# A change to a kernel

A Trainium2 kernel in Tile for eight cores. Each change is traced through the code before it is run; then its result is given, and at the end why.

## The kernel

This version passes the check below.

~~~python
import ml_dtypes
import numpy as np
import concourse.bass as bass
import concourse.tile as tile
from concourse import mybir
BF = mybir.dt.bfloat16
F16 = mybir.dt.float16
F32 = mybir.dt.float32
I32 = mybir.dt.int32
ALU = mybir.AluOpType
ACTF = mybir.ActivationFunctionType
AX = mybir.AxisListType
CAPS = (48, 64)
SERVED = 32
GROUPS = [list(range(8))]
CORES = ("core_a", "core_b", "hbm")
def input_shard_spec():
    return {
        "x": (CORES, None, None),
    }
def _quaternion_table():
    left = [[(0, 1), (1, -1), (2, -1), (3, -1)],
            [(1, 1), (0, 1), (3, -1), (2, 1)],
            [(2, 1), (3, 1), (0, 1), (1, -1)],
            [(3, 1), (2, -1), (1, 1), (0, 1)]]
    right = [[(0, 1), (1, -1), (2, -1), (3, -1)],
             [(1, 1), (0, 1), (3, 1), (2, -1)],
             [(2, 1), (3, -1), (0, 1), (1, 1)],
             [(3, 1), (2, 1), (1, -1), (0, 1)]]
    conj = [1, -1, -1, -1]
    t = np.zeros((13, 2, 37), np.float32)
    for jj in range(2):
        for i in range(4):
            for a in range(4):
                q, s = left[i][a]
                t[q, jj, i * 4 + a] = s
        for jt in range(2):
            for a in range(4):
                q, s = right[a][2 * jt + jj]
                t[8 + q, jj, 16 + jt * 4 + a] = s * conj[q]
        t[12, jj, 24] = 1
        for r in range(8):
            t[r, jj, 25 + r] = 1
        for r in range(4):
            t[8 + r, jj, 33 + r] = 1
    return t.reshape(13, 74).astype(ml_dtypes.bfloat16)
def _serve_overflow(tc, ins, sb, ps, xr, oh, pos, over, rev, ones, ident, res):
    nc = tc.nc
    w1, b1, w2, b2 = (ins["L0_ffn_" + n] for n in ("w1", "b1", "w2", "b2"))
    w1v = w1.rearrange("e (k p) f -> p e k f", p=128)
    n_ = SERVED
    loose = dict(channel_multiplier=0, allow_small_or_imprecise_dtypes=True)
    lim = sb.tile([128, 2, 8], F32, name="o_lim")
    for t in range(2):
        nc.gpsimd.iota(lim[:, t, :], [[256, 8]], base=CAPS[t], **loose)
    slot = sb.tile([128, n_], F32, name="o_slot")
    nc.gpsimd.iota(slot[:], [[1, n_]], base=0, **loose)
    steps = sb.tile([1, 8, 8], F32, name="o_steps")
    nc.gpsimd.iota(steps[:], [[0, 8], [n_, 8]], base=0, **loose)
    base = sb.tile([1, 8], F32, name="o_base")
    nc.gpsimd.iota(base[:], [[256, 8]], base=CAPS[0], **loose)
    for t in range(2):
        nc.vector.scalar_tensor_tensor(lim[:, t, :], lim[:, t, :], pos[:, t:t + 1], oh[:, t, :],
                                       op0=ALU.is_le, op1=ALU.mult)
    beyond = sb.tile([128, 2], F32, name="o_beyond")
    nc.vector.reduce_max(beyond[:], lim[:], axis=AX.X)
    posx = sb.tile([128, 2], F32, name="o_posx")
    nc.vector.scalar_tensor_tensor(posx[:], pos[:], 1.0, beyond[:], op0=ALU.add, op1=ALU.mult)
    nc.vector.tensor_scalar_add(posx[:], posx[:], -1.0)
    ov = sb.tile([1, 8], F32, name="o_ov")
    nc.vector.tensor_tensor(ov[:], over[:, 0, :], over[:, 1, :], op=ALU.max)
    rem = sb.tile([1, 8], F32, name="o_rem")
    nc.vector.tensor_scalar_add(rem[:], over[:, 1, :], float(CAPS[1] - CAPS[0]))
    nc.vector.scalar_tensor_tensor(rem[:], ov[:], 0.0, rem[:], op0=ALU.is_gt, op1=ALU.mult)
    nc.vector.tensor_tensor(steps[:], rem[:].unsqueeze(2).to_broadcast([1, 8, 8]), steps[:], op=ALU.is_gt)
    n_steps = sb.tile([1, 1], F32, name="o_n")
    nc.vector.reduce_sum(n_steps[:], steps[:].rearrange("p e i -> p (e i)"), axis=AX.X)
    n_int = sb.tile([1, 1], I32, name="o_ni")
    nc.vector.tensor_copy(n_int[:], n_steps[:])
    top = sb.tile([1, 1], F32, name="o_top")
    hit = sb.tile([1, 8], F32, name="o_hit")
    mine = sb.tile([1, 8], F32, name="o_mine")
    eid = sb.tile([1, 1], I32, name="o_eid")
    off = sb.tile([1, 8], F32, name="o_off8")
    offb = sb.tile([1, 1], BF, name="o_offb")
    offs = sb.tile([128, 1], F32, name="o_off")
    posd = sb.tile([128, 2], F32, name="o_posd")
    go = sb.tile([128, 2, n_], BF, name="o_g")
    got = sb.tile([n_, 2, 128], BF, name="o_gt")
    xg = sb.tile([128, 2, n_], BF, name="o_xg")
    a1 = [sb.tile([128, 2, 512], BF, name=f"o_w1{i}") for i in range(4)]
    a2 = sb.tile([128, 8, 256], BF, name="o_w2")
    c1 = sb.tile([16, 128], BF, name="o_b1r")
    c2 = sb.tile([1, 256], BF, name="o_b2r")
    bias = sb.tile([128, 16], F32, name="o_b1")
    sig = sb.tile([128, 8, n_], BF, name="o_sg")
    h = sb.tile([128, 8, n_], BF, name="o_h")
    ysb = sb.tile([n_, 256], BF, name="o_y")
    count = nc.values_load(n_int[0:1, 0:1], min_val=0, max_val=64)
    with tc.For_i(0, count) as _:
        nc.vector.reduce_max(top[:], rem[:], axis=AX.X)
        nc.vector.scalar_tensor_tensor(hit[:], rem[:], top[:], rev[0:1, 0, :], op0=ALU.is_ge, op1=ALU.mult)
        nc.vector.reduce_max(top[:], hit[:], axis=AX.X)
        nc.vector.tensor_scalar(eid[:], top[:], -1.0, 8.0, op0=ALU.mult, op1=ALU.add)
        nc.vector.tensor_scalar(mine[:], rev[0:1, 0, :], top[:], None, op0=ALU.is_equal)
        nc.vector.tensor_tensor(off[:], mine[:], base[:], op=ALU.mult)
        nc.vector.reduce_max(offb[:], off[:], axis=AX.X)
        nc.vector.scalar_tensor_tensor(rem[:], mine[:], float(-n_), rem[:], op0=ALU.mult, op1=ALU.add)
        nc.vector.scalar_tensor_tensor(base[:], mine[:], float(n_), base[:], op0=ALU.mult, op1=ALU.add)
        e = nc.values_load(eid[0:1, 0:1], engines=[mybir.EngineType.SP], min_val=0, max_val=7)
        for q in range(2):
            for i in (1, 0):
                f0 = i * 1024 + q * 512
                nc.sync.dma_start(a1[2 * q + i][:], w1v[:, bass.ds(e, 1), :, f0:f0 + 512])
            if q == 0:
                nc.sync.dma_start(c1[:], b1[bass.ds(e, 1), :].rearrange("o (j p) -> (o j) p", p=128))
                nc.sync.dma_start(c2[:], b2[bass.ds(e, 1), :])
        nc.sync.dma_start(a2[:], w2[bass.ds(e, 1), :, :].rearrange("o (j p) d -> p (o j) d", p=128))
        op_ = ps.tile([128, 1], F32, tag="b", name="o_op")
        nc.tensor.matmul(op_[:], ones[0:1, 0:128], offb[:], start=True, stop=True)
        nc.vector.tensor_copy(offs[:], op_[:])
        nc.vector.tensor_scalar(posd[:], posx[:], offs[:], None, op0=ALU.subtract)
        for t in range(2):
            nc.vector.tensor_scalar(go[:, t, :], slot[:], posd[:, t:t + 1], None, op0=ALU.is_equal)
        xp = ps.tile([128, 2, n_], F32, tag="b", name="o_xp")
        for d in range(2):
            for t in range(2):
                nc.tensor.matmul(xp[:, d, :], xr[:, t, d * 128:(d + 1) * 128], go[:, t, :],
                                 start=(d == 0 and t == 0), stop=(d == 1 and t == 1))
        nc.vector.tensor_copy(xg[:], xp[:])
        gp = ps.tile([n_, 2, 128], BF, tag="b", name="o_gp")
        for t in range(2):
            nc.tensor.transpose(gp[:, t, :], go[:, t, :], ident[:])
        nc.scalar.copy(got[:], gp[:])
        bp = ps.tile([128, 16], F32, tag="b", name="o_bp")
        nc.tensor.matmul(bp[:], c1[:], ident[0:16, 0:16], start=True, stop=True)
        nc.vector.tensor_copy(bias[:], bp[:])
        for q in range(2):
            hp = ps.tile([128, 4, 2, n_], F32, tag="b", name="o_hp")
            for j in range(4):
                for i in (1, 0):
                    for d in range(2):
                        nc.tensor.matmul(hp[:, j, i, :], a1[2 * q + i][:, d, j * 128:(j + 1) * 128],
                                         xg[:, d, :], start=(j == 0 and i == 1 and d == 0),
                                         stop=(j == 3 and i == 0 and d == 1))
            for j in range(4):
                k = 4 * q + j
                nc.scalar.activation(sig[:, k, :], hp[:, j, 1, :], ACTF.Sigmoid, bias=bias[:, 8 + k:9 + k])
            for j in range(4):
                k = 4 * q + j
                nc.vector.scalar_tensor_tensor(h[:, k, :], hp[:, j, 0, :], bias[:, k:k + 1], sig[:, k, :],
                                               op0=ALU.add, op1=ALU.mult)
        yp = ps.tile([n_, 256], F32, tag="b", name="o_yp")
        nc.tensor.matmul(yp[:], ones[0:1, 0:n_], c2[:], start=True, stop=False)
        for j in range(8):
            nc.tensor.matmul(yp[:], h[:, j, :], a2[:, j, :], start=False, stop=(j == 7))
        nc.scalar.copy(ysb[:], yp[:])
        rp = ps.tile([128, 2, 256], F32, tag="b", name="o_rp")
        for t in range(2):
            nc.tensor.matmul(rp[:, t, :], got[:, t, :], ysb[:], start=(t == 0), stop=(t == 1))
        nc.vector.tensor_tensor(res[:], rp[:], res[:], op=ALU.add)
def kernel(tc, ins, outs):
    nc = tc.nc
    ins = {k: v[tuple(slice(None) for _ in v.shape)] for k, v in ins.items()}
    x, out = ins["x"], outs[0][:, :, :]
    cond, qr, gate = ins["cond_256"], ins["L0_cond_q_right"], ins["L0_cond_spectral_gate"]
    rw, rb = ins["L0_ffn_router_w"], ins["L0_ffn_router_b"]
    w1, b1, w2, b2 = (ins["L0_ffn_" + n] for n in ("w1", "b1", "w2", "b2"))
    pid = nc.sync.partition_id()
    table = nc.inline_tensor(_quaternion_table(), name="quat_table")
    with (
        tc.sbuf_pool(name="sb", bufs=1) as sb,
        tc.sbuf_pool(name="hp", bufs=4) as hp,
        tc.psum_pool(name="ps", bufs=4) as ps,
        tc.psum_pool(name="psy", bufs=1) as psy,
        tc.manual_schedule(),
    ):
        gs = sb.tile([13, 64], BF, name="gs")
        nc.gpsimd.dma_start(gs[12:13, :], gate.rearrange("a b c d -> (a b c) d"))
        rwt = sb.tile([128, 4, 8], BF, name="rwt")
        rwv = rw.rearrange("(i c) e -> c i e", c=64)
        nc.gpsimd.dma_start(rwt[64:128], rwv)
        st = sb.tile([13, 2, 37], BF, name="st")
        nc.scalar.dma_start(st[:], table[:, :].rearrange("r (j c) -> r j c", j=2))
        nc.sync.dma_start(gs[0:8, :], cond[:, :])
        nc.sync.dma_start(gs[8:12, :], qr[:, :])
        xn = sb.tile([128, 2, 256], BF, name="xn")
        nc.scalar.dma_start(xn[:], x[0].rearrange("(p two) d -> p two d", two=2))
        nc.sync.dma_start(rwt[0:64], rwv)
        rbt = sb.tile([1, 8], BF, name="rbt")
        nc.sync.dma_start(rbt[:], rb.unsqueeze(0))
        nc.scalar.preload_act_table(ACTF.Sigmoid)
        w1t = sb.tile([128, 2, 2048], BF, name="w1t")
        w1v = w1.rearrange("e (k p) f -> p e k f", p=128)
        for k in range(2):
            nc.sync.dma_start(w1t[:, k, :], w1v[:, bass.ds(pid, 1), k, :])
        b1r = sb.tile([16, 128], BF, name="b1r")
        nc.sync.dma_start(b1r[:], b1[bass.ds(pid, 1), :].rearrange("o (j p) -> (o j) p", p=128))
        b2r = sb.tile([1, 256], BF, name="b2r")
        nc.sync.dma_start(b2r[:], b2[bass.ds(pid, 1), :])
        w2t = sb.tile([128, 8, 256], BF, name="w2t")
        nc.sync.dma_start(w2t[:], w2[bass.ds(pid, 1), :, :].rearrange("o (j p) d -> p (o j) d", p=128))
        ident = sb.tile([128, 128], BF, name="ident")
        nc.gpsimd.memset(ident[:], 1.0)
        nc.gpsimd.affine_select(
            out=ident[:], in_=ident[:], compare_op=ALU.is_equal, fill=0.0, base=0,
            pattern=[[1, 128]], channel_multiplier=-1,
        )
        tri = sb.tile([128, 128], BF, name="tri")
        nc.gpsimd.memset(tri[:], 1.0)
        nc.gpsimd.affine_select(
            out=tri[:], in_=tri[:], compare_op=ALU.is_gt, fill=0.0, base=0,
            pattern=[[1, 128]], channel_multiplier=-1,
        )
        rev = sb.tile([128, 2, 8], F32, name="rev")
        nc.gpsimd.iota(rev[:], [[0, 2], [-1, 8]], base=8, channel_multiplier=0,
                       allow_small_or_imprecise_dtypes=True)
        erow = sb.tile([1, 2, 8], BF, name="erow")
        nc.gpsimd.iota(erow[:], [[0, 2], [256, 8]], base=0, channel_multiplier=0,
                       allow_small_or_imprecise_dtypes=True)
        wtab = sb.tile([128, 512], F16, name="wtab")
        nc.gpsimd.iota(wtab[:], [[16, 4], [256, 8], [1, 16]], base=0, channel_multiplier=0,
                       allow_small_or_imprecise_dtypes=True)
        res = sb.tile([128, 2, 256], F32, name="res")
        ones = sb.tile([128, 512], BF, name="ones")
        nc.vector.memset(ones[:], 1.0)
        caps = sb.tile([1, 2, 8], F32, name="caps")
        nc.vector.memset(caps[:, 0, :], float(CAPS[0]))
        nc.vector.memset(caps[:, 1, :], float(CAPS[1]))
        half = sb.tile([128, 2], F32, name="half")
        nc.vector.memset(half[:], -0.5)
        i2 = sb.tile([128, 64], BF, name="i2")
        nc.vector.tensor_add(i2[:], ident[:, 0:64], ident[:, 64:128])
        yb = [psy.tile([128, 512], F32, name=f"yb{i}") for i in range(4)]
        def keep_warm(n, cols=512):
            for _ in range(n):
                nc.tensor.matmul(yb[3][:, 0:cols], ones[:, 0:128], ones[:, 0:cols], start=True, stop=True)
        keep_warm(4)
        keep_warm(1, 256)
        qp = ps.tile([128, 37], F32, tag="b", name="qp")
        nc.tensor.matmul(qp[0:64, :], gs[:], st[:, 0, :], start=True, stop=True)
        nc.tensor.matmul(qp[64:128, :], gs[:], st[:, 1, :], start=True, stop=True)
        keep_warm(1)
        keep_warm(1, 384)
        xt = sb.tile([128, 2, 2, 128], BF, name="xt")
        xtp = ps.tile([128, 2, 2, 128], BF, tag="b", name="xtp")
        for t in range(2):
            for d in range(2):
                nc.tensor.transpose(xtp[:, d, t, :], xn[:, t, d * 128:(d + 1) * 128], ident[:])
        q = sb.tile([128, 37], F32, name="q")
        nc.vector.tensor_copy(q[:], qp[:])
        sq = sb.tile([128, 12], F32, name="sq")
        nrm = sb.tile([128, 2], F32, name="nrm")
        for i, (a, b) in enumerate(((25, 33), (33, 37))):
            nc.vector.tensor_tensor_reduce(sq[:, a - 25:b - 25], q[:, a:b], q[:, a:b], 1.0, 1e-8,
                                           ALU.mult, ALU.add, nrm[:, i:i + 1])
        rs = sb.tile([128, 2], F32, name="rs")
        nc.gpsimd.tensor_tensor(rs[:], nrm[:], half[:], op=ALU.pow)
        pm = sb.tile([128, 2, 4, 4], F32, name="pm")
        nc.vector.tensor_tensor(
            pm[:],
            q[:, 0:16].rearrange("p (i a) -> p i a", i=4).unsqueeze(1).to_broadcast([128, 2, 4, 4]),
            q[:, 16:24].rearrange("p (t a) -> p t a", t=2).unsqueeze(2).to_broadcast([128, 2, 4, 4]),
            op=ALU.mult,
        )
        m = sb.tile([128, 2, 4], F32, name="m")
        nc.vector.reduce_sum(m[:], pm[:], axis=AX.X)
        rot = sb.tile([128, 8, 64], BF, name="rot")
        mf = m[:].rearrange("p t i -> p (t i)")
        nc.gpsimd.tensor_tensor(
            rot[:, 0:6, :], mf[:, 0:6].unsqueeze(2).to_broadcast([128, 6, 64]),
            i2[:].unsqueeze(1).to_broadcast([128, 6, 64]), op=ALU.mult)
        for c in range(6, 8):
            nc.scalar.activation(rot[:, c, :], i2[:], ACTF.Copy, scale=mf[:, c:c + 1])
        nc.scalar.copy(xt[:], xtp[:])
        wp = sb.tile([128, 2, 8, 4], F32, name="wp")
        nc.vector.tensor_tensor(
            wp[:],
            rwt[:].rearrange("p i e -> p e i").unsqueeze(1).to_broadcast([128, 2, 8, 4]),
            m[:].unsqueeze(2).to_broadcast([128, 2, 8, 4]),
            op=ALU.mult,
        )
        wr = sb.tile([128, 2, 8], F32, name="wr")
        nc.vector.reduce_sum(wr[:], wp[:], axis=AX.X)
        scg = sb.tile([128, 1], F32, name="scg")
        nc.vector.tensor_scalar(scg[:], rs[:, 0:1], rs[:, 1:2], q[:, 24:25], op0=ALU.mult, op1=ALU.mult)
        xts = sb.tile([128, 2, 2, 128], BF, name="xts")
        nc.scalar.activation(xts[:], xtp[:], ACTF.Copy, scale=scg[:])
        wrh = sb.tile([128, 2, 2, 8], BF, name="wrh")
        nc.vector.tensor_scalar(wrh[:, 0], wr[:], scg[:], None, op0=ALU.mult)
        nc.vector.scalar_tensor_tensor(wrh[:, 1], wr[:], scg[:], wrh[:, 0], op0=ALU.mult,
                                       op1=ALU.subtract)
        rotv = rot[:].rearrange("p (t i) c -> p t (i c)", t=2)
        keep_warm(2, 256)
        lg = ps.tile([128, 2, 8], F32, tag="b", name="lg")
        nc.tensor.matmul(lg[:, 0, :], ones[0:1, 0:128], rbt[:], start=True, stop=False)
        nc.tensor.matmul(lg[:, 1, :], ones[0:1, 0:128], rbt[:], start=False, stop=False)
        for h in range(2):
            for t in range(2):
                for d in range(2):
                    nc.tensor.matmul(lg[:, t, :], xt[:, d, t, :], wrh[:, h, d, :],
                                     start=False, stop=(t == 1 and d == 1 and h == 1))
        rk = ps.tile([128, 2, 8], F32, tag="b", name="rk")
        nc.tensor.matmul(rk[:].rearrange("p t e -> p (t e)"), ones[0:1, 0:128],
                         erow[:].rearrange("p t e -> p (t e)"), start=True, stop=False)
        xr = sb.tile([128, 2, 256], BF, name="xr")
        for t in range(2):
            xrp = ps.tile([128, 256], F32, tag="b", name="xrp")
            for d in range(2):
                nc.tensor.matmul(xrp[:], xts[:, d, t, :], rotv[:, d, :], start=(d == 0), stop=(d == 1))
            nc.scalar.copy(xr[:, t, :], xrp[:])
        keep_warm(1)
        mx = sb.tile([128, 2], F32, name="mx")
        nc.vector.reduce_max(mx[:], lg[:], axis=AX.X)
        hit = sb.tile([128, 2, 8], F32, name="hit")
        for t in range(2):
            nc.vector.scalar_tensor_tensor(hit[:, t, :], lg[:, t, :], mx[:, t:t + 1], rev[:, t, :],
                                           op0=ALU.is_ge, op1=ALU.mult)
        first = sb.tile([128, 2], F32, name="first")
        nc.vector.reduce_max(first[:], hit[:], axis=AX.X)
        oh = sb.tile([128, 2, 8], BF, name="oh")
        nc.vector.tensor_tensor(oh[:], rev[:], first[:].unsqueeze(2).to_broadcast([128, 2, 8]),
                                op=ALU.is_equal)
        nc.tensor.matmul(rk[:].rearrange("p t e -> p (t e)"), tri[:],
                         oh[:].rearrange("p t e -> p (t e)"), start=False, stop=False)
        nc.tensor.matmul(rk[:, 1, :], ones[:, 0:128], oh[:, 0, :], start=False, stop=True)
        cnt = ps.tile([1, 2, 8], F32, tag="b", name="cnt")
        for c, t in ((0, 0), (1, 0), (1, 1)):
            nc.tensor.matmul(cnt[:, c, :], ones[:, 0:1], oh[:, t, :], start=(c == 0), stop=(t == 1))
        keep_warm(2)
        sel = sb.tile([128, 2, 8], F32, name="sel")
        nc.vector.tensor_tensor(sel[:], rk[:], oh[:], op=ALU.mult)
        pos = sb.tile([128, 2], F32, name="pos")
        nc.vector.reduce_sum(pos[:], sel[:], axis=AX.X)
        g = sb.tile([128, 2, 512], BF, name="g")
        for t, c0, c1 in ((0, 0, 384), (1, 0, 384), (1, 384, 512)):
            nc.vector.tensor_scalar(g[:, t, c0:c1], wtab[:, c0:c1], pos[:, t:t + 1], None,
                                    op0=ALU.is_equal)
        over = sb.tile([1, 2, 8], F32, name="over")
        nc.vector.tensor_tensor(over[:], cnt[:], caps[:], op=ALU.subtract)
        flag = sb.tile([1, 1], I32, name="flag")
        nc.vector.reduce_max(flag[:], over[:].rearrange("p t e -> p (t e)"), axis=AX.X)
        nc.gpsimd.tensor_copy(res[:], xn[:])
        xs = [sb.tile([128, 8, 2, w], BF, name=f"xs{w}") for w in (48, 16)]
        xin = [sb.tile([128, 8, 2, w], BF, name=f"xin{w}") for w in (48, 16)]
        yi = [sb.tile([128, 3, 256], BF, name="yia"), sb.tile([128, 1, 256], BF, name="yib")]
        ys = [sb.tile([128, 3, 256], BF, name="ysa"), sb.tile([128, 1, 256], BF, name="ysb")]
        ob = [sb.tile([128, 256], BF, name=f"ob{t}") for t in range(2)]
        every = [sb.tile([128, 8, 256], BF, name=f"every{t}") for t in range(2)]
        with tc.collective(
            replica_groups=GROUPS,
            shared_outs=[a[:] for a in (*xin, *yi, *every)], sems=6,
        ) as cc:
            def dispatch(ph):
                inc = cc.remote_dma_broadcast_einops(
                    xin[ph][:].rearrange("p s d r -> p s (d r)"),
                    xs[ph][:].rearrange("p s d r -> p s (d r)"),
                    remote_sem=cc.sems[ph], rearrange="R p S f -> S p R f")
                cc.wait_inc(cc.sems[ph], inc, acquire=[xin[ph][:]])
            xgp = []
            for d in range(2):
                xgp.append(ps.tile([128, 512], F32, tag="b", name="xgp"))
                for t in range(2):
                    nc.tensor.matmul(xgp[d][:, 0:384], xr[:, t, d * 128:(d + 1) * 128], g[:, t, 0:384],
                                     start=(t == 0), stop=False)
                nc.tensor.matmul(xgp[d][:, 384:512], xr[:, 1, d * 128:(d + 1) * 128], g[:, 1, 384:512],
                                 start=False, stop=True)
            for ph, c0, n in ((0, 0, 3), (1, 384, 1)):
                for d in range(2):
                    dst = xs[ph][:, :, d, :].rearrange("p e (n r) -> p n e r", n=n)
                    src = xgp[d][:, c0:c0 + 128 * n].rearrange("p (n e r) -> p n e r", n=n, e=8)
                    if d == 1:
                        nc.scalar.copy(dst, src)
                    else:
                        nc.vector.tensor_copy(dst, src)
                dispatch(ph)
            b1p = ps.tile([128, 16], F32, tag="b", name="b1p")
            nc.tensor.matmul(b1p[:], b1r[:], ident[0:16, 0:16], start=True, stop=True)
            b1c = sb.tile([128, 16], F32, name="b1c")
            nc.vector.tensor_copy(b1c[:], b1p[:])
            gt = sb.tile([128, 4, 2, 128], BF, name="gt")
            for t in range(2):
                gtp = ps.tile([128, 4, 128], BF, tag="b", name="gtp")
                for n in range(3 + t):
                    nc.tensor.transpose(gtp[:, n, :], g[:, t, n * 128:(n + 1) * 128], ident[:])
                nc.scalar.copy(gt[:, 0:3 + t, t, :], gtp[:, 0:3 + t, :])
            yparts = [[(0, 0, 0, 0, 256), (0, 256, 1, 0, 128), (1, 0, 2, 0, 256), (1, 256, 1, 128, 128)],
                      [(2, 0, 0, 0, 128), (3, 0, 0, 128, 128)]]
            def init_y(ph):
                for bank, c, _, f, w in yparts[ph]:
                    nc.tensor.matmul(yb[bank][:, c:c + w], ones[0:1, 0:128], b2r[:, f:f + w],
                                     start=(c == 0), stop=False)
            init_y(0)
            keep_warm(2)
            overflow = nc.values_load(flag[0:1, 0:1], min_val=-64, max_val=256)
            with tc.If(overflow > 0):
                _serve_overflow(tc, ins, sb, ps, xr, oh, pos, over, rev, ones, ident, res)
            hs = {}
            def ffn1(ph, j):
                nn = 3 if ph == 0 else 1
                w = nn * 128
                if ph == 0:
                    hps = [ps.tile([128, 512], F32, tag="b", name="hps")[:, 0:w] for _ in range(2)]
                else:
                    both = ps.tile([128, 512], F32, tag="b", name="hps")
                    hps = [both[:, 0:w], both[:, w:2 * w]]
                for i, ag in enumerate((1, 0)):
                    for d in range(2):
                        nc.tensor.matmul(
                            hps[i],
                            w1t[:, d, ag * 1024 + j * 128: ag * 1024 + (j + 1) * 128],
                            xin[ph][:, :, d, :].rearrange("p k (n r) -> p n k r", n=nn),
                            start=(d == 0 and (ph == 0 or i == 0)),
                            stop=(d == 1 and (ph == 0 or i == 1)))
                sig = hp.tile([128, 384], BF, tag="sg", name="sg")
                nc.scalar.activation(sig[:, 0:w], hps[0], ACTF.Sigmoid, bias=b1c[:, 8 + j:9 + j])
                h = hp.tile([128, 384], BF, tag="h", name="h")
                nc.vector.scalar_tensor_tensor(h[:, 0:w], hps[1], b1c[:, j:j + 1], sig[:, 0:w],
                                               op0=ALU.add, op1=ALU.mult)
                hs[ph, j] = h
            def ffn2(ph, j):
                h = hs.pop((ph, j))
                for i, (bank, c, n, f, w) in enumerate(yparts[ph]):
                    nc.tensor.matmul(yb[bank][:, c:c + w], h[:, n * 128:(n + 1) * 128],
                                     w2t[:, j, f:f + w], start=False, stop=(j == 7 and (ph == 1 or c > 0)))
                if j < 7:
                    return
                for bank, c, n, f, w in yparts[ph]:
                    dst, src = ys[ph][:, n, f:f + w], yb[bank][:, c:c + w]
                    if bank % 2 == 0:
                        nc.vector.tensor_copy(dst, src)
                    else:
                        nc.scalar.copy(dst, src)
                inc = cc.remote_dma_broadcast_einops(
                    yi[ph][:], ys[ph][:], remote_sem=cc.sems[2 + ph],
                    rearrange="R (S r) n d -> S (R r) n d")
                cc.wait_inc(cc.sems[2 + ph], inc, acquire=[yi[ph][:]])
            for j in range(8):
                ffn1(0, j)
                if j >= 2:
                    ffn2(0, j - 2)
            init_y(1)
            ffn1(1, 0)
            ffn2(0, 6)
            ffn1(1, 1)
            ffn2(0, 7)
            ffn1(1, 2)
            ffn1(1, 3)
            for j in range(4, 8):
                ffn1(1, j)
                ffn2(1, j - 4)
            for j in range(4, 8):
                ffn2(1, j)
            ops = []
            for t in range(2):
                op_ = ps.tile([128, 256], F32, tag="b", name="op")
                ops.append(op_)
                for n in range(3):
                    nc.tensor.matmul(op_[:], gt[:, n, t, :], yi[0][:, n, :],
                                     start=(n == 0), stop=(n == 2 and t == 0))
            ov = out.rearrange("b (p t) d -> t p b d", t=2)
            for t in range(2):
                if t == 1:
                    nc.tensor.matmul(ops[1][:], gt[:, 3, 1, :], yi[1][:, 0, :], start=False, stop=True)
                nc.vector.tensor_tensor(ob[t][:], ops[t][:], res[:, t, :], op=ALU.add)
                inc = cc.remote_dma_broadcast_einops(
                    every[t][:], ob[t][:], remote_sem=cc.sems[4 + t], repeat="R p f -> S p R f")
                cc.wait_inc(cc.sems[4 + t], inc, acquire=[every[t][:]])
                (nc.sync if t == 0 else nc.scalar).dma_start(ov[t], every[t][:])
~~~

## The check

Each version is built for the chip and then run in the instruction-level simulator with its race detector on. The run must end, and the outputs must be finite and agree with the reference within bounds. A version can fail by a data race, a semaphore race, a deadlock, NaN or inf, wrong values, a read of memory that it has not written, or a refusal by the build. The simulator fills memory that was never written with NaN and refuses most reads of bytes that still belong to an earlier tile. Tile gives a tile its slot at its first write; tiles of one tag take their slots in the order in which the code first writes them, while other ready work may be reordered; a deadlock over slots is found when the kernel is built.

## Change 1, to the kernel above

~~~diff
--- before.py
+++ after.py
@@ -324,9 +324,9 @@
         nc.tensor.matmul(rk[:].rearrange("p t e -> p (t e)"), tri[:],
                          oh[:].rearrange("p t e -> p (t e)"), start=False, stop=False)
         nc.tensor.matmul(rk[:, 1, :], ones[:, 0:128], oh[:, 0, :], start=False, stop=True)
-        cnt = ps.tile([1, 2, 8], F32, tag="b", name="cnt")
+        cnt = ps.tile([128, 2, 8], F32, tag="b", name="cnt")
         for c, t in ((0, 0), (1, 0), (1, 1)):
-            nc.tensor.matmul(cnt[:, c, :], ones[:, 0:1], oh[:, t, :], start=(c == 0), stop=(t == 1))
+            nc.tensor.matmul(cnt[:, c, :], ones[:, 0:128], oh[:, t, :], start=(c == 0), stop=(t == 1))
         keep_warm(2)
         sel = sb.tile([128, 2, 8], F32, name="sel")
         nc.vector.tensor_tensor(sel[:], rk[:], oh[:], op=ALU.mult)
@@ -337,12 +337,13 @@
             nc.vector.tensor_scalar(g[:, t, c0:c1], wtab[:, c0:c1], pos[:, t:t + 1], None,
                                     op0=ALU.is_equal)
         over = sb.tile([1, 2, 8], F32, name="over")
-        nc.vector.tensor_tensor(over[:], cnt[:], caps[:], op=ALU.subtract)
+        nc.vector.tensor_tensor(over[:], cnt[0:1], caps[:], op=ALU.subtract)
         flag = sb.tile([1, 1], I32, name="flag")
         nc.vector.reduce_max(flag[:], over[:].rearrange("p t e -> p (t e)"), axis=AX.X)
         nc.gpsimd.tensor_copy(res[:], xn[:])
-        xs = [sb.tile([128, 8, 2, w], BF, name=f"xs{w}") for w in (48, 16)]
-        xin = [sb.tile([128, 8, 2, w], BF, name=f"xin{w}") for w in (48, 16)]
+        xs = [sb.tile([128, 8, w], BF, name=f"xs{w}") for w in (96, 34)]
+        xin = [sb.tile([128, 8, w], BF, name=f"xin{w}") for w in (96, 34)]
+        nc.scalar.copy(xs[1][:, :, 32:34], cnt[:, 1, :].unsqueeze(2).to_broadcast([128, 8, 2]))
         yi = [sb.tile([128, 3, 256], BF, name="yia"), sb.tile([128, 1, 256], BF, name="yib")]
         ys = [sb.tile([128, 3, 256], BF, name="ysa"), sb.tile([128, 1, 256], BF, name="ysb")]
         ob = [sb.tile([128, 256], BF, name=f"ob{t}") for t in range(2)]
@@ -353,9 +354,7 @@
         ) as cc:
             def dispatch(ph):
                 inc = cc.remote_dma_broadcast_einops(
-                    xin[ph][:].rearrange("p s d r -> p s (d r)"),
-                    xs[ph][:].rearrange("p s d r -> p s (d r)"),
-                    remote_sem=cc.sems[ph], rearrange="R p S f -> S p R f")
+                    xin[ph][:], xs[ph][:], remote_sem=cc.sems[ph], rearrange="R p S f -> S p R f")
                 cc.wait_inc(cc.sems[ph], inc, acquire=[xin[ph][:]])
             xgp = []
             for d in range(2):
@@ -367,7 +366,7 @@
                                  start=False, stop=True)
             for ph, c0, n in ((0, 0, 3), (1, 384, 1)):
                 for d in range(2):
-                    dst = xs[ph][:, :, d, :].rearrange("p e (n r) -> p n e r", n=n)
+                    dst = xs[ph][:, :, d * 16 * n:(d + 1) * 16 * n].rearrange("p e (n r) -> p n e r", n=n)
                     src = xgp[d][:, c0:c0 + 128 * n].rearrange("p (n e r) -> p n e r", n=n, e=8)
                     if d == 1:
                         nc.scalar.copy(dst, src)
@@ -391,25 +390,29 @@
                     nc.tensor.matmul(yb[bank][:, c:c + w], ones[0:1, 0:128], b2r[:, f:f + w],
                                      start=(c == 0), stop=False)
             init_y(0)
-            keep_warm(2)
             overflow = nc.values_load(flag[0:1, 0:1], min_val=-64, max_val=256)
             with tc.If(overflow > 0):
                 _serve_overflow(tc, ins, sb, ps, xr, oh, pos, over, rev, ones, ident, res)
+            hb = [ps.tile([128, 512], F32, tag="b", name=f"hb{i}") for i in range(4)]
             hs = {}
             def ffn1(ph, j):
                 nn = 3 if ph == 0 else 1
                 w = nn * 128
                 if ph == 0:
-                    hps = [ps.tile([128, 512], F32, tag="b", name="hps")[:, 0:w] for _ in range(2)]
+                    hps = [hb[2 * (j % 2) + i][:, 0:w] for i in range(2)]
                 else:
-                    both = ps.tile([128, 512], F32, tag="b", name="hps")
+                    both = hb[j % 4]
                     hps = [both[:, 0:w], both[:, w:2 * w]]
                 for i, ag in enumerate((1, 0)):
                     for d in range(2):
+                        dst, src = hps[i], xin[ph][:, :, d * 16 * nn:(d + 1) * 16 * nn]
+                        if ph == 0:
+                            src = src.rearrange("p k (n r) -> p n k r", n=nn)
+                        else:
+                            dst = dst.rearrange("p (k r) -> p k r", k=8).shape_from_register(shapes[1])
+                            src = src.shape_from_register(shapes[0])
                         nc.tensor.matmul(
-                            hps[i],
-                            w1t[:, d, ag * 1024 + j * 128: ag * 1024 + (j + 1) * 128],
-                            xin[ph][:, :, d, :].rearrange("p k (n r) -> p n k r", n=nn),
+                            dst, w1t[:, d, ag * 1024 + j * 128: ag * 1024 + (j + 1) * 128], src,
                             start=(d == 0 and (ph == 0 or i == 0)),
                             stop=(d == 1 and (ph == 0 or i == 1)))
                 sig = hp.tile([128, 384], BF, tag="sg", name="sg")
@@ -435,7 +438,18 @@
                     yi[ph][:], ys[ph][:], remote_sem=cc.sems[2 + ph],
                     rearrange="R (S r) n d -> S (R r) n d")
                 cc.wait_inc(cc.sems[2 + ph], inc, acquire=[yi[ph][:]])
+            wide = sb.tile([1, 2], F32, name="wide")
+            width = sb.tile([1, 1], I32, name="width")
+            shapes = [nc.tensor.shape_register(i) for i in range(2)]
+            def measure():
+                nc.vector.reduce_max(wide[:, 0:1], xin[1][0:1, :, 32], axis=AX.X)
+                nc.vector.tensor_scalar(wide[:, 1:2], wide[:, 0:1], -48.0, 1.0, op0=ALU.add, op1=ALU.max)
+                nc.vector.tensor_scalar(width[:], wide[:, 1:2], 16.0, None, op0=ALU.min)
+                w = nc.values_load(width[0:1, 0:1], engines=[mybir.EngineType.PE], min_val=1, max_val=16)
+                nc.tensor.move_shape(shapes, [[(34, 8), (1, w)], [(16, 8), (1, w)]])
             for j in range(8):
+                if j == 4:
+                    measure()
                 ffn1(0, j)
                 if j >= 2:
                     ffn2(0, j - 2)
~~~

### Trace

1. Hunks in order.
 - `cnt` grows from `[1,2,8]` to `[128,2,8]` (PSUM tag "b", 64 B per partition), with `ones[:, 0:128]` as the stationary operand.
 - `over` reads `cnt[0:1]`. `xs`/`xin` become `[128,8,96]` and `[128,8,34]`, and a ScalarE copy writes columns 32:34 of `xs[1]`.
 - `dispatch` loses its rearranges, and the fill slices become `d*16*n`.
 - `keep_warm(2)` after `init_y(0)` goes. Four tiles `hb` (tag "b") replace the rotating `hps`. Phase 1 matmuls take shapes from registers.
 - New `wide`, `width`, `shapes` and `measure()`, called at j == 4.

2. `cnt` arithmetic. The matmuls run as (c,t) = (0,0), (1,0), (1,1), with start only on c == 0. The first clears the bank's bits on the quadrants it writes, now all four. (1,0) meets clear bits in columns 8–15 and overwrites; (1,1) adds. This matches the Trainium skill's PSUM page: a matmul without `first_mm` adds where the bit is set and overwrites where it is clear. Every partition therefore holds the t=0 count in c=0 and the full count in c=1. `cnt[0:1]` is `[1,2,8]`, which matches `caps`.

3. `cnt` has two readers: VectorE (`over`) and ScalarE (`nc.scalar.copy(xs[1][:, :, 32:34], ...)`). Could they collide in the bank? Both are ordinary tile accesses, and same-bank accesses of two engines within one tensor are serialized by Tile. The input is `[128,8]` broadcast to `[128,8,2]` with step 0, read only; the output is bf16 in SBUF. Counts up to 256 are exact in bf16.

4. Slots of tag "b" before the collective. First writes run qp, xtp, lg, rk, xrp, xrp, cnt, then, inside it, xgp, xgp, b1p, gtp, gtp. With four slots, `cnt` follows `lg`, the first `xgp` follows `rk` or an `xrp`. Does the extra reader of `cnt` form a cycle? The ACT copy needs the `cnt` matmuls and, as the two readers are serialized, the VectorE read for `over`, and is written before the ACT copies of `xgp`. Nothing that it waits for needs a later slot.

5. Layout of the dispatch buffers. Phase 0: n = 3, so d = 0 takes 0:48 and d = 1 takes 48:96. Phase 1: n = 1, 0:16 and 16:32, with 32:34 for the count, 34 in all. Every element of `xs[1]` is written: 0:16 by VectorE, 16:34 by ScalarE, before `dispatch(1)`. The pattern "R p S f -> S p R f" now acts on three-axis tiles with f = 96 or 34; source R's row for destination S lands at `xin[p, R, :]`. So `xin[1][0, s, 32]` on core e is the number of tokens that source s has for expert e.

6. `measure()`. `reduce_max` takes `xin[1][0:1, :, 32]`, `[1,8]` with step 34, into `wide[:,0:1]`. Then −48, max 1, min 16 into int32 `width`. Counts 30, 50 and 70 give widths 1, 2 and 16. The load bounds `min_val=1, max_val=16` hold always. Who orders the read against the remote write? `cc.wait_inc(cc.sems[1], inc, acquire=[xin[1][:]])` is issued in `dispatch(1)`, earlier in the code, and the read is of that same tile.

7. Could PE stall for ever at j == 4? PE's `values_load` needs `width`, which needs phase 1 arrivals. Each sender's phase 1 dispatch needs its own `xgp` work and its own copy of `cnt` into `xs[1]`, both of which precede its own `measure`. No core's dispatch follows another core's result, so no cycle forms. Phase 0's return exchange comes later for all.

8. Are the rows skipped by the width needed? Phase 1 slots are ranks 48..63 (`wtab` at n = 3: 48 + 256e + r). A token there has rank < count, so r < count − 48 ≤ w for all sources. At w = 16 all are covered. First-half tokens with rank ≥ 48 are not in `g[:,0,384:512]` and belong to the overflow path.

9. Register shapes. Source `[(34,8),(1,w)]` fits rows of 34 elements from offset 0 or 16; last index 7·34 + 16 + 15 = 269 < 272. Destination `[(16,8),(1,w)]` writes columns 16k + r, at most 127, inside `hps[i]` of 128. Both have 8w elements. The old order "p n k r" with n = 1 gave the same columns. `shapes` is bound before the first phase 1 call, and `move_shape` sits earlier on PE than those matmuls. The definitions of `shape_register` and `shape_from_register` are not printed, and the Trainium skill does not say how matmul operands take them.

10. `hb` in phase 0. j = 0 uses hb0,1; j = 1 uses hb2,3; j = 2 reuses hb0,1, and waits for the sigmoid on hb0 and the VectorE op on hb1. j = 7 uses hb2,3. All four have columns 0–383 written by j = 1. First writes run hb0..hb3, after `gtp` and the overflow tiles, whose readers do not need `hb`.

11. Phase 1: (1,0) hb0, (1,1) hb1, (1,2) hb2, (1,3) hb3, (1,4) hb0, ..., (1,7) hb3. The start at i = 0, d = 0 clears the bank's bits; i = 1, d = 0 overwrites its w columns per group; d = 1 adds. The activation still reads all 128 columns. What is in columns with r ≥ w? Clearing touches bits, not data, so they hold phase 0 values at (1,0)..(1,3) and remain from there. Columns 0–255 lie within 0–383: the same tile, written, finite. Neither NaN nor an earlier tile's bytes is met.

12. Where does that stale matter go? Column m of `h` becomes row m of `ys[1]` only, so good rows stay clean. Bad rows travel home and meet `gt[:, 3, 1, :]`, whose row is all zero because no token has that rank. Finite times zero adds nothing. `gt[:,3,0,:]` is unwritten, but `ops[0]` runs only n < 3.

13. Tail. `op` tiles first write after `hb` is last read at (1,7); none of those reads depends on `op`. The removed `keep_warm(2)` only wrote `yb[3]`, which `init_y(1)` starts afresh with start at c == 0. SBUF growth is about 64 B of data plus two tiny tiles, far from the limit.

14. No fault was found on the printed lines. The riskiest access is the full-width read of partly rewritten `hb` banks. It is closed by phase 0's `hb[2 * (j % 2) + i][:, 0:w]`, which fills 384 columns of each, and by the zero rows of `gt`. The unseen shape-register calls remain the main uncertainty. The forecast is a pass.

Verdict before the run: it passes the check (chance of passing: 75 in 100).

### Result

The version passed the check.

## Why change 1 passed

A near version read memory that it had not written, or went out of bounds:

~~~text
concourse.bass_interp.WorkerFailure: Worker process crashed during simulation: 1 (exit code 1), 2 (exit code 1), 3 (exit code 1), 4 (exit code 1), 5 (exit code 1), 6 (exit code 1), 7 (exit code 1), 8 (exit code 1)
Worker 1 raised RuntimeError: Attempt to read data for psum tensor hps_639 (id: 41) accessed memory that's potentially conflicting with
- hps_609 (line 401, id: 37)
(The other workers' errors are in this exception's `raised`, and on stderr.)
~~~

From that version to this one:

~~~diff
--- before.py
+++ after.py
@@ -394,4 +394,5 @@
             with tc.If(overflow > 0):
                 _serve_overflow(tc, ins, sb, ps, xr, oh, pos, over, rev, ones, ident, res)
+            hb = [ps.tile([128, 512], F32, tag="b", name=f"hb{i}") for i in range(4)]
             hs = {}
             def ffn1(ph, j):
@@ -399,7 +400,7 @@
                 w = nn * 128
                 if ph == 0:
-                    hps = [ps.tile([128, 512], F32, tag="b", name="hps")[:, 0:w] for _ in range(2)]
+                    hps = [hb[2 * (j % 2) + i][:, 0:w] for i in range(2)]
                 else:
-                    both = ps.tile([128, 512], F32, tag="b", name="hps")
+                    both = hb[j % 4]
                     hps = [both[:, 0:w], both[:, w:2 * w]]
                 for i, ag in enumerate((1, 0)):
~~~

Phase 1 narrows each matmul to `8*w` columns, through `src.shape_from_register(shapes[0])` and `shapes[1]`, with `w` between 1 and 16. The sigmoid and the VectorE op still read all 128 columns of `hps[0]` and `hps[1]`. Whenever `w` is below 16, some columns they read were not written by that phase's matmuls.

`both = hb[j % 4]` keeps this right. Each `hb` tile was filled over columns 0 to 383 in phase 0 by `hps = [hb[2 * (j % 2) + i][:, 0:w] for i in range(2)]`, and phase 1 reads only 0 to 255 of the same tile. The leftovers are finite. They become rows of `ys[1]` that meet zero rows of `gt[:, 3, 1, :]`.

The near version differs only in taking a new `ps.tile` named `hps` for every use. In phase 1 that tile inherits a slot whose unwritten columns still belong to an older `hps`. The message names `hps_639` as the tile that was read and `hps_609`, from line 401, as the earlier one; by the hunk's numbering, line 401 of the near version is the phase 0 line that takes `hps`. Only the sigmoid and the VectorE op read an `hps` tile; the message does not say which of the two was refused. The deciding rule is the check's, confirmed by the message: most reads of bytes that still belong to an earlier tile are refused, the one of `hps_639` among them. Nothing was run on a chip.

The trace in hindsight. The forecast was right. Step 11 decided it: it asked what columns with r ≥ w hold, and answered with the same tile's phase 0 values in columns 0–383; step 12 then followed them to zero rows of `gt`. Step 9 rested on the unprinted definitions of `shape_register` and `shape_from_register`; the pass settles that the build and simulator accept them on matmul operands. It also bears out the slot order stated in step 10, and that the cross-core stall asked about in step 7 does not occur. Which widths the inputs produced is not shown.

To carry over. When a matmul's written width becomes a runtime value while its readers keep the full width, check that the remaining columns were written earlier under the same PSUM tile, and follow those stale columns to a zero factor.
